# Channel attention layer followed by dilated local attention on four images

A Trainium2 kernel in Tile, and a series of changes to it. Each change is traced through the code, then its result is given.

`first_pass` walks each image in 32 blocks of four rows: TensorE projects into PSUM, ScalarE copies the result into a 12-row `ring`, the depthwise taps run one block behind, and a Gram matrix accumulates in `gram`; its softmax and the pooled gate are folded into `mix` and `bias`. `second_pass` takes images in pairs and runs a skewed loop of `NB + 4` trips: trip `i` does `conv_v(i)`, `layer0(i - 1)`, `position(i - 2)` and `qkv(i - 2)`, and attends for block `a = i - 4`. Four 12-row rings, `uring`, `hring`, `kring` and `vring`, carry rows between these stages, so a slot is rewritten three blocks after it was filled. VectorE forms key and value products, TensorE sums scores through `pick` and spreads weights through `spread`, and GpSimd fills reflected borders. Tracked reads and writes of each buffer keep conflicting accesses in the order of the code.

## The inputs

The reference program's inputs, by name, type and shape:

~~~text
x: float32 [4, 192, 128, 128]
L0_conv_w_qkv: float32 [768, 192, 1, 1]
L0_conv_w_dw: float32 [768, 1, 3, 3]
L0_conv_w_proj: float32 [192, 192, 1, 1]
L0_conv_w_fc1: float32 [12, 192, 1, 1]
L0_conv_b_fc1: float32 [12]
L0_conv_w_fc2: float32 [192, 12, 1, 1]
L0_conv_b_fc2: float32 [192]
L0_conv_temperature: float32 [8, 1, 1]
L1_conv_pos_w: float32 [192, 1, 3, 3]
L1_conv_pos_b: float32 [192]
L1_conv_qkv_w: float32 [576, 192]
L1_conv_proj_w: float32 [192, 192]
~~~

## The kernel

This version passes the check below.

~~~python
from contextlib import ExitStack
import concourse.bass as bass
import concourse.tile as tile
from concourse import mybir
from concourse._compat import with_exitstack
F32 = mybir.dt.float32
AF = mybir.ActivationFunctionType
ALU = mybir.AluOpType
AX = mybir.AxisListType
B, C, H, W = 4, 192, 128, 128
HEADS0 = 8
CH0 = C // HEADS0
RED = 12
NPX = H * W
HALF = 96
G = 64
NG = 3
RB = 4
NB = H // RB
PX = RB * W
RING = 12
NT = 9
HD1 = 32
NS = NG * NT * 4
def segments(row, n=RB):
    out, done = [], 0
    while done < n:
        slot = (row + done) % RING
        length = min(n - done, RING - slot)
        out.append((slot, length, done))
        done += length
    return out
def dwconv_taps(nc, out, ring, w, row, start, side=None):
    slot = row % RING
    start(out, ring[:, slot : slot + RB, 1 : W + 1])
    done = [4]
    if side is not None:
        for t in (3, 5):
            term = rows3(side())
            nc.scalar.activation(term, ring[:, slot : slot + RB, t - 3 : t - 3 + W], AF.Copy, scale=w[:, t : t + 1])
            nc.gpsimd.tensor_add(out, out, term)
            done.append(t)
    for t in range(NT):
        if t in done:
            continue
        dy, dx = t // 3 - 1, t % 3
        for slot, n, o in segments(row + dy):
            nc.vector.scalar_tensor_tensor(
                out[:, o : o + n, :],
                ring[:, slot : slot + n, dx : dx + W],
                w[:, t : t + 1],
                out[:, o : o + n, :],
                ALU.mult,
                ALU.add,
            )
def rows3(t):
    return t.rearrange("p (r w) -> p r w", w=W)
@with_exitstack
def channel_attention_then_dilated_attention(ctx: ExitStack, tc: tile.TileContext, d, out: bass.AP):
    nc = tc.nc
    x = d["x"]
    const = ctx.enter_context(tc.tile_pool(name="const", bufs=1))
    dram = ctx.enter_context(tc.tile_pool(name="dram", bufs=2, space=bass.MemoryType.DRAM))
    def load(pool, name):
        t = pool.tile(list(d[name].shape), F32, tag=name, name=name)
        nc.sync.dma_start(t, d[name])
        return t
    ident = load(const, "ident")
    mixes, biases = [], []
    for p in range(B // 2):
        mix = const.tile([128, NG, NG, 128], F32, tag=f"mix{p}", name=f"mix{p}")
        nc.gpsimd.memset(mix, 0.0)
        mixes.append(mix)
        biases.append(const.tile([128, NG], F32, tag=f"bias{p}", name=f"bias{p}"))
    first_pass(tc, d, x, load, dram, ident, mixes, biases)
    second_pass(tc, d, x, load, ident, mixes, biases, out)
def first_pass(tc, d, x, load, dram, ident, mixes, biases):
    nc = tc.nc
    with ExitStack() as ctx:
        wts = ctx.enter_context(tc.tile_pool(name="p1w", bufs=1))
        rings = ctx.enter_context(tc.tile_pool(name="p1r", bufs=1))
        xs_p = ctx.enter_context(tc.tile_pool(name="p1x", bufs=4))
        qk_p = ctx.enter_context(tc.tile_pool(name="p1q", bufs=6))
        tr_p = ctx.enter_context(tc.tile_pool(name="p1t", bufs=6))
        junk_p = ctx.enter_context(tc.tile_pool(name="p1j", bufs=2))
        side_p = ctx.enter_context(tc.tile_pool(name="p1z", bufs=6))
        st = ctx.enter_context(tc.tile_pool(name="p1s", bufs=2))
        ps_u = ctx.enter_context(tc.tile_pool(name="p1pu", bufs=3, space=bass.MemoryType.PSUM))
        ps_t = ctx.enter_context(tc.tile_pool(name="p1pt", bufs=3, space=bass.MemoryType.PSUM))
        ps_g = ctx.enter_context(tc.tile_pool(name="p1pg", bufs=2, space=bass.MemoryType.PSUM))
        wqk, dwqk = load(wts, "wqk"), load(wts, "dwqk")
        wl, dwl = load(wts, "wl"), load(wts, "dwl")
        wprojT, wprojI = load(wts, "wprojT"), load(wts, "eye")
        fc1T, bfc1, fc2T, bfc2 = (load(wts, n) for n in ("fc1T", "bfc1", "fc2T", "bfc2"))
        tempr, mask = load(wts, "tempr"), load(wts, "mask")
        nc.vector.tensor_add(wprojI, wprojI, wprojT)
        ring = rings.tile([128, 3, RING, W + 2], F32, tag="ring", name="ring")
        nc.gpsimd.memset(ring, 0.0)
        attn = rings.tile([HALF, 2, C], F32, tag="attn", name="attn")
        nc.gpsimd.memset(attn, 0.0)
        def first_tap(mt):
            def start(o, i):
                nc.scalar.activation(o, i, AF.Copy, scale=dwqk[:, mt, 4:5])
            return start
        def side():
            return side_p.tile([128, PX], F32, tag="side", name="side")
        for b in range(B):
            gram = st.tile([HALF, 2, HALF], F32, tag="gram", name=f"gram{b}")
            ssq = st.tile([128, 3, NB], F32, tag="ssq", name=f"ssq{b}")
            xsum = st.tile([HALF, 2, NB], F32, tag="xsum", name=f"xsum{b}")
            xcol = st.tile([HALF, 2, 2, H], F32, tag="xcol", name=f"xcol{b}")
            xrow = st.tile([HALF, 2, 3], F32, tag="xrow", name=f"xrow{b}")
            nc.gpsimd.memset(gram, 0.0)
            nc.gpsimd.memset(xrow, 0.0)
            if b:
                nc.gpsimd.memset(ring[:, :, RING - 1, :], 0.0)
            for i in range(NB + 1):
                if i < NB:
                    xt = xs_p.tile([HALF, 2, PX], F32, tag="xt", name=f"xt{b}_{i}")
                    nc.sync.dma_start(
                        xt, x[b, :, i * RB : (i + 1) * RB, :].rearrange("(s p) h w -> p s (h w)", p=HALF)
                    )
                    slot = i * RB % RING
                    for mt in range(3):
                        pu = ps_u.tile([128, PX], F32, tag="pu", name=f"pu{b}_{i}_{mt}")
                        for s in range(2):
                            nc.tensor.matmul(
                                pu, wqk[:, s, mt * 128 : (mt + 1) * 128], xt[:, s, :], start=s == 0, stop=s == 1
                            )
                        nc.scalar.copy(ring[:, mt, slot : slot + RB, 1 : W + 1], rows3(pu))
                    for s in range(2):
                        junk = junk_p.tile([128, PX], F32, tag="junk", name=f"jx{b}_{i}_{s}")
                        nc.scalar.activation(junk[:HALF], xt[:, s, :], AF.Copy, accum_out=xsum[:, s, i : i + 1])
                        nc.gpsimd.tensor_copy(
                            xcol[:, s, :, i * RB : (i + 1) * RB].rearrange("p c r -> p r c"),
                            rows3(xt[:, s, :])[:, :, 0 : W : W - 1],
                        )
                    if i == 0:
                        nc.vector.tensor_reduce(xrow[:, :, 2:3], xt[:, :, 0:W], AX.X, ALU.add)
                    if i == NB - 1:
                        nc.vector.tensor_reduce(xrow[:, :, 0:1], xt[:, :, PX - W : PX], AX.X, ALU.add)
                if i == 0:
                    continue
                j = i - 1
                if i == NB:
                    nc.gpsimd.memset(ring[:, :, H % RING, :], 0.0)
                qks = []
                for mt in range(3):
                    qk = qk_p.tile([128, PX], F32, tag="qk", name=f"qk{b}_{j}_{mt}")
                    dwconv_taps(nc, rows3(qk), ring[:, mt], dwqk[:, mt, :], j * RB, first_tap(mt), side)
                    junk = junk_p.tile([128, PX], F32, tag="junk", name=f"jq{b}_{j}_{mt}")
                    nc.scalar.activation(junk, qk, AF.Square, accum_out=ssq[:, mt, j : j + 1])
                    qks.append(qk)
                pg = ps_g.tile([HALF, 2, HALF], F32, tag="pg", name=f"pg{b}_{j}")
                qkTs = []
                for r in range(RB):
                    pt = ps_t.tile([128, 3, 128], F32, tag="pt", name=f"pt{b}_{j}_{r}")
                    for mt in range(3):
                        nc.tensor.transpose(pt[:, mt, :], qks[mt][:, r * W : (r + 1) * W], ident)
                    qkT = tr_p.tile([128, 2 * C], F32, tag="qkT", name=f"qkT{b}_{j}_{r}")
                    nc.scalar.copy(qkT, pt.rearrange("p m c -> p (m c)"))
                    qkTs.append(qkT)
                for s in range(2):
                    for r in range(RB):
                        nc.tensor.matmul(
                            pg[:, s, :],
                            qkTs[r][:, s * HALF : (s + 1) * HALF],
                            qkTs[r][:, C + s * HALF : C + (s + 1) * HALF],
                            start=r == 0,
                            stop=r == RB - 1,
                        )
                nc.vector.tensor_add(gram, gram, pg)
            small = lambda shape, name: st.tile(shape, F32, tag=name, name=f"{name}{b}")
            p0 = (b % 2) * G
            mix, bias = mixes[b // 2], biases[b // 2]
            rn = small([128, 3], "rn")
            nc.vector.reduce_sum(rn, ssq, axis=AX.X)
            nc.scalar.activation(rn, rn, AF.Sqrt)
            nc.vector.tensor_scalar_max(rn, rn, 1e-12)
            nc.vector.reciprocal(rn, rn)
            rnd = dram.tile([2 * C], F32, tag="rnd", name=f"rnd{b}")
            nc.sync.dma_start(rnd.rearrange("(m p) -> p m", p=128), rn)
            rq = small([HALF, 2], "rq")
            rk = small([HALF, C], "rk")
            nc.sync.dma_start(rq, rnd[0:C].rearrange("(s p) -> p s", p=HALF))
            nc.sync.dma_start(rk, rnd[C : 2 * C].unsqueeze(0).to_broadcast([HALF, C]))
            nc.vector.tensor_mul(rq, rq, tempr)
            for s in range(2):
                a = small([HALF, HALF], "a")
                nc.vector.scalar_tensor_tensor(
                    a, gram[:, s, :], rq[:, s : s + 1], rk[:, s * HALF : (s + 1) * HALF], ALU.mult, ALU.mult
                )
                nc.vector.tensor_add(a, a, mask)
                nm, sm = small([HALF, 1], "nm"), small([HALF, 1], "sm")
                nc.vector.tensor_reduce(nm, a, AX.X, ALU.max, negate=True)
                nc.scalar.activation(a, a, AF.Exp, bias=nm, accum_out=sm)
                nc.vector.reciprocal(sm, sm)
                nc.vector.tensor_scalar_mul(attn[:, s, s * HALF : (s + 1) * HALF], a, sm)
            for k in range(NG):
                pm = ps_u.tile([128, PX], F32, tag="pu", name=f"pm{b}_{k}")
                for s in range(2):
                    nc.tensor.matmul(
                        pm[p0 : p0 + G, :C],
                        attn[:, s, k * G : (k + 1) * G],
                        wprojT[:, s, :],
                        start=s == 0,
                        stop=s == 1,
                    )
                nc.vector.tensor_copy(
                    mix[p0 : p0 + G, k, :, p0 : p0 + G], pm[p0 : p0 + G, :C].rearrange("p (m o) -> p m o", o=G)
                )
            tot = small([HALF, 2], "tot")
            nc.vector.reduce_sum(tot, xsum, axis=AX.X)
            col = small([HALF, 2, 2], "col")
            nc.vector.reduce_sum(col, xcol, axis=AX.X)
            reach = small([HALF, 2, 3, 3], "reach")
            cut = small([HALF, 2, 3, 2], "cut")
            nc.vector.tensor_sub(reach[:, :, :, 1], tot.unsqueeze(2).to_broadcast([HALF, 2, 3]), xrow)
            for e, c in enumerate((1, 0)):
                nc.vector.tensor_copy(cut[:, :, :, e], col[:, :, c : c + 1].to_broadcast([HALF, 2, 3]))
                nc.vector.tensor_sub(cut[:, :, 0, e], cut[:, :, 0, e], xcol[:, :, c, H - 1])
                nc.vector.tensor_sub(cut[:, :, 2, e], cut[:, :, 2, e], xcol[:, :, c, 0])
                nc.vector.tensor_sub(reach[:, :, :, 2 * e], reach[:, :, :, 1], cut[:, :, :, e])
            pool = small([HALF, 2], "pool")
            pl = ps_g.tile([HALF, 2, HALF], F32, tag="pg", name=f"pl{b}")
            for m in range(2):
                for s in range(2):
                    nc.tensor.matmul(
                        pl[:, m, :NT],
                        wl[:, s, m * HALF : (m + 1) * HALF],
                        reach[:, s].rearrange("p y x -> p (y x)"),
                        start=s == 0,
                        stop=s == 1,
                    )
            lt = small([HALF, 2, NT], "lt")
            nc.vector.tensor_mul(lt, pl[:, :, :NT], dwl)
            nc.vector.reduce_sum(pool, lt, axis=AX.X)
            nc.vector.tensor_scalar_mul(pool, pool, 1.0 / NPX)
            pf = ps_g.tile([HALF, 2, HALF], F32, tag="pg", name=f"pf{b}")
            for s in range(2):
                nc.tensor.matmul(pf[:RED, 0, 0:1], fc1T[:, s, :], pool[:, s : s + 1], start=s == 0, stop=s == 1)
            hid = small([RED, 1], "hid")
            nc.vector.tensor_scalar(hid, pf[:RED, 0, 0:1], bfc1, 0.0, ALU.add, ALU.max)
            pf2 = ps_g.tile([HALF, 2, HALF], F32, tag="pg", name=f"pf2{b}")
            for m in range(2):
                nc.tensor.matmul(
                    pf2[:, m, 0:1], fc2T[:, m * HALF : (m + 1) * HALF], hid, start=True, stop=True
                )
            gate, sig = small([HALF, 2], "gate"), small([HALF, 2], "sig")
            nc.vector.tensor_add(gate, pf2[:, :, 0], bfc2)
            nc.scalar.activation(sig, gate, AF.Sigmoid)
            nc.vector.tensor_mul(gate, gate, sig)
            pb = ps_t.tile([128, 3, 128], F32, tag="pt", name=f"pb{b}")
            for m in range(NG):
                for s in range(2):
                    nc.tensor.matmul(
                        pb[p0 : p0 + G, m, 0:1],
                        wprojI[:, s, m * G : (m + 1) * G],
                        gate[:, s : s + 1],
                        start=s == 0,
                        stop=s == 1,
                    )
            nc.vector.tensor_copy(bias[p0 : p0 + G, :], pb[p0 : p0 + G, :, 0])
def second_pass(tc, d, x, load, ident, mixes, biases, out):
    nc = tc.nc
    with ExitStack() as ctx:
        wts = ctx.enter_context(tc.tile_pool(name="p2w", bufs=1))
        rings = ctx.enter_context(tc.tile_pool(name="p2r", bufs=1))
        xp = ctx.enter_context(tc.tile_pool(name="p2x", bufs=3))
        w4 = ctx.enter_context(tc.tile_pool(name="p2a", bufs=4))
        w3 = ctx.enter_context(tc.tile_pool(name="p2b", bufs=3))
        w2 = ctx.enter_context(tc.tile_pool(name="p2c", bufs=2))
        w1 = ctx.enter_context(tc.tile_pool(name="p2d", bufs=1))
        ps_c = ctx.enter_context(tc.tile_pool(name="p2pc", bufs=2, space=bass.MemoryType.PSUM))
        ps_e = ctx.enter_context(tc.tile_pool(name="p2pe", bufs=3, space=bass.MemoryType.PSUM))
        ps_s = ctx.enter_context(tc.tile_pool(name="p2ps", bufs=1, space=bass.MemoryType.PSUM))
        wv, wp, wqkv, wo = (load(wts, n) for n in ("wv", "wp", "wqkv", "wo"))
        dwv, posw, posb = (load(wts, n) for n in ("dwv", "posw", "posb"))
        pick, spread = load(wts, "pick"), load(wts, "spread")
        nc.vector.tensor_scalar_add(posw[:, :, 4], posw[:, :, 4], 1.0)
        uring = rings.tile([128, NG, RING, W + 2], F32, tag="uring", name="uring")
        hring = rings.tile([128, NG, RING, W + 2], F32, tag="hring", name="hring")
        kring = rings.tile([128, NG, RING, W + 6], F32, tag="kring", name="kring")
        vring = rings.tile([128, NG, RING, W + 6], F32, tag="vring", name="vring")
        nc.gpsimd.memset(uring, 0.0)
        nc.gpsimd.memset(hring, 0.0)
        def mm3(ps, w, m, rhs, start=True, stop=True):
            for k in range(NG):
                nc.tensor.matmul(ps, w[:, k, m, :], rhs[k], start=start and k == 0, stop=stop and k == NG - 1)
        for p in range(B // 2):
            mix, bias = mixes[p], biases[p]
            xts, qs = {}, {}
            if p:
                nc.gpsimd.memset(uring[:, :, RING - 1, :], 0.0)
                nc.gpsimd.memset(hring[:, :, RING - 1, :], 0.0)
            def conv_v(i):
                xt = xp.tile([128, NG, PX], F32, tag="xt", name=f"x{p}_{i}")
                for im in range(2):
                    nc.sync.dma_start(
                        xt[im * G : (im + 1) * G],
                        x[2 * p + im, :, i * RB : (i + 1) * RB, :].rearrange("(g c) h w -> c g (h w)", c=G),
                    )
                xts[i] = [xt[:, k, :] for k in range(NG)]
                slot = i * RB % RING
                for m in range(NG):
                    pc = ps_c.tile([128, PX], F32, tag="pc", name=f"pu{p}_{i}_{m}")
                    mm3(pc, wv, m, xts[i])
                    nc.scalar.copy(uring[:, m, slot : slot + RB, 1 : W + 1], rows3(pc))
                if i == NB - 1:
                    nc.gpsimd.memset(uring[:, :, H % RING, :], 0.0)
            def layer0(i):
                vs = []
                for g in range(NG):
                    v = w3.tile([128, PX], F32, tag="v", name=f"v{p}_{i}_{g}")
                    dwconv_taps(
                        nc,
                        rows3(v),
                        uring[:, g],
                        dwv[:, g, :],
                        i * RB,
                        lambda o, a, g=g: nc.scalar.activation(o, a, AF.Copy, scale=dwv[:, g, 4:5]),
                    )
                    vs.append(v)
                xt = xts.pop(i)
                slot = i * RB % RING
                for m in range(NG):
                    pc = ps_c.tile([128, PX], F32, tag="pc", name=f"ph{p}_{i}_{m}")
                    mm3(pc, wp, m, xt, stop=False)
                    mm3(pc, mix, m, vs, start=False)
                    nc.scalar.activation(
                        hring[:, m, slot : slot + RB, 1 : W + 1], rows3(pc), AF.Identity, bias=bias[:, m : m + 1]
                    )
                if i == NB - 1:
                    nc.gpsimd.memset(hring[:, :, H % RING, :], 0.0)
            def position(i):
                ys = []
                for g in range(NG):
                    y = w4.tile([128, PX], F32, tag="y", name=f"y{p}_{i}_{g}")
                    dwconv_taps(
                        nc,
                        rows3(y),
                        hring[:, g],
                        posw[:, g, :],
                        i * RB,
                        lambda o, a, g=g: nc.scalar.activation(
                            o, a, AF.Identity, bias=posb[:, g : g + 1], scale=posw[:, g, 4:5]
                        ),
                    )
                    ys.append(y)
                return ys
            def qkv(i, ys):
                slot = i * RB % RING
                q = w2.tile([128, NG, PX], F32, tag="q", name=f"q{p}_{i}")
                qs[i] = q
                for g in range(NG):
                    pad = g + 1
                    for which, ring in ((0, None), (1, kring), (2, vring)):
                        pc = ps_c.tile([128, PX], F32, tag="pc", name=f"pq{p}_{i}_{g}_{which}")
                        mm3(pc, wqkv, which * NG + g, ys)
                        if ring is None:
                            nc.scalar.copy(q[:, g, :], pc)
                            continue
                        rows = ring[:, g, slot : slot + RB, :]
                        nc.scalar.copy(rows[:, :, 3 : 3 + W], rows3(pc))
                        nc.gpsimd.tensor_copy(rows[:, :, 3 - pad : 3], rows[:, :, 3 + pad : 3 : -1])
                        nc.gpsimd.tensor_copy(
                            rows[:, :, 3 + W : 3 + W + pad], rows[:, :, W + 1 : W + 1 - pad : -1]
                        )
                        cols = slice(3 - pad, 3 + W + pad)
                        if i == 0:
                            for r in range(1, pad + 1):
                                nc.gpsimd.tensor_copy(ring[:, g, RING - r, cols], ring[:, g, r, cols])
            def reflect_below():
                for g in range(NG):
                    pad = g + 1
                    cols = slice(3 - pad, 3 + W + pad)
                    for ring in (kring, vring):
                        for r in range(1, pad + 1):
                            nc.gpsimd.tensor_copy(
                                ring[:, g, (H - 1 + r) % RING, cols], ring[:, g, (H - 1 - r) % RING, cols]
                            )
            def windows(ring, i, g, t):
                dil = g + 1
                dy, dx = (t // 3 - 1) * dil, (t % 3 - 1) * dil
                for slot, n, o in segments(i * RB + dy):
                    yield ring[:, g, slot : slot + n, 3 + dx : 3 + dx + W], slice(o * W, (o + n) * W)
            def scores(i):
                q = qs.pop(i)
                sc = ps_s.tile([128, PX], F32, tag="sc", name=f"sc{p}_{i}")
                for n in range(NG * NT):
                    g, t = divmod(n, NT)
                    prod = w3.tile([128, PX], F32, tag="prod", name=f"prod{p}_{i}_{n}")
                    for win, px in windows(kring, i, g, t):
                        nc.vector.tensor_mul(rows3(prod[:, px]), rows3(q[:, g, px]), win)
                    nc.tensor.matmul(
                        sc[:NS, :],
                        pick[:, NS - 4 - 4 * n : 2 * NS - 4 - 4 * n],
                        prod,
                        start=n == 0,
                        stop=n == NG * NT - 1,
                    )
                s_sb = w1.tile([NS, PX], F32, tag="s_sb", name=f"s{p}_{i}")
                nc.scalar.copy(s_sb, sc[:NS, :])
                return s_sb
            def softmax(i, s_sb):
                st = ps_s.tile([128, RB, NS], F32, tag="st", name=f"st{p}_{i}")
                for r in range(RB):
                    nc.tensor.transpose(st[:, r, :], s_sb[:, r * W : (r + 1) * W], ident[:NS, :NS])
                nh = RB * NG
                e = w2.tile([128, RB, NS], F32, tag="e", name=f"e{p}_{i}")
                mx = w2.tile([128, nh, 4], F32, tag="mx", name=f"mx{p}_{i}")
                sm = w2.tile([128, nh, 4], F32, tag="sm", name=f"sm{p}_{i}")
                by_tap = lambda a: a.rearrange("p r (g t f) -> p (r g) t f", t=NT, f=4)
                over = lambda a: a.rearrange("p r (g t f) -> p (r g) f t", t=NT, f=4)
                wide = lambda a: a.unsqueeze(2).to_broadcast([128, nh, NT, 4])
                nc.vector.tensor_reduce(mx, over(st), AX.X, ALU.max)
                nc.vector.tensor_sub(by_tap(e), by_tap(st), wide(mx))
                nc.scalar.activation(e, e, AF.Exp, scale=HD1**-0.5)
                nc.vector.reduce_sum(sm, over(e), axis=AX.X)
                nc.vector.reciprocal(sm, sm)
                nc.vector.tensor_mul(by_tap(e), by_tap(e), wide(sm))
                return e
            def weights(i, e):
                pe = ps_s.tile([128, PX], F32, tag="pe", name=f"pe{p}_{i}")
                for r in range(RB):
                    nc.tensor.transpose(pe[:NS, r * W : (r + 1) * W], e[:, r, :], ident)
                e_sb = w1.tile([NS, PX], F32, tag="e_sb", name=f"e_sb{p}_{i}")
                nc.scalar.copy(e_sb, pe[:NS, :])
                return e_sb
            def mixed(i, e_sb):
                accs = []
                for g in range(NG):
                    acc = w4.tile([128, PX], F32, tag="acc", name=f"acc{p}_{i}_{g}")
                    for t in range(NT):
                        n = g * NT + t
                        ex = ps_e.tile([128, PX], F32, tag="ex", name=f"ex{p}_{i}_{n}")
                        nc.tensor.matmul(ex, spread[:, n, :], e_sb, start=True, stop=True)
                        term = acc
                        if t:
                            term = w3.tile([128, PX], F32, tag="term", name=f"term{p}_{i}_{n}")
                        for win, px in windows(vring, i, g, t):
                            nc.vector.tensor_mul(rows3(term[:, px]), rows3(ex[:, px]), win)
                        if t:
                            nc.gpsimd.tensor_add(acc, acc, term)
                    accs.append(acc)
                for m in range(NG):
                    pc = ps_c.tile([128, PX], F32, tag="pc", name=f"po{p}_{i}_{m}")
                    mm3(pc, wo, m, accs)
                    o = w3.tile([128, PX], F32, tag="o", name=f"o{p}_{i}_{m}")
                    nc.scalar.copy(o, pc)
                    for im in range(2):
                        nc.sync.dma_start(
                            out[2 * p + im, m * G : (m + 1) * G, i * RB : (i + 1) * RB, :].rearrange(
                                "c h w -> c (h w)"
                            ),
                            o[im * G : (im + 1) * G, :],
                        )
            for i in range(NB + 4):
                a = i - 4
                if i < NB:
                    conv_v(i)
                if a == NB - 1:
                    reflect_below()
                if a >= 0:
                    s_sb = scores(a)
                    e = softmax(a, s_sb)
                if 0 <= i - 1 < NB:
                    layer0(i - 1)
                if a >= 0:
                    e_sb = weights(a, e)
                ys = position(i - 2) if 0 <= i - 2 < NB else None
                if a >= 0:
                    mixed(a, e_sb)
                if ys is not None:
                    qkv(i - 2, ys)
def _shapes_only():
    import numpy as np
    f = np.float32
    head = np.arange(HALF) // CH0
    eye = np.eye(C, dtype=f).reshape(2, HALF, C).transpose(1, 0, 2)
    pick = np.zeros((128, 2 * NS - 4), f)
    pick[np.arange(128), NS - 4 + np.arange(128) // HD1] = 1
    spread = np.zeros((NS, NG * NT, 128), f)
    for row in range(NS):
        spread[row, row // 4, row % 4 * HD1 : (row % 4 + 1) * HD1] = 1
    return {
        "ident": np.eye(128, dtype=f),
        "mask": np.where(head[:, None] == head[None, :], 0.0, -1e30).astype(f),
        "eye": eye,
        "pick": pick,
        "spread": spread,
    }
def _laid_out(inputs):
    import numpy as np
    a = {k: np.asarray(v) for k, v in inputs.items()}
    wq = a["L0_conv_w_qkv"][:, :, 0, 0]
    dw = a["L0_conv_w_dw"][:, 0].reshape(4 * C, NT)
    wproj = a["L0_conv_w_proj"][:, :, 0, 0]
    w1 = a["L1_conv_qkv_w"]
    def halves(w):
        return w.reshape(2, HALF, -1).transpose(1, 0, 2)
    def twice(w):
        g = w.reshape(NG, G, -1).transpose(1, 0, 2)
        return np.concatenate([g, g])
    def pair(w):
        m = w.shape[0] // G
        t = w.reshape(m, G, NG, G).transpose(3, 2, 0, 1)
        z = np.zeros((2, G, NG, m, 2, G), w.dtype)
        z[0, :, :, :, 0] = t
        z[1, :, :, :, 1] = t
        return z.reshape(128, NG, m, 128)
    out = {
        "x": a["x"],
        "wqk": halves(wq[: 2 * C].T),
        "dwqk": dw[: 2 * C].reshape(3, 128, NT).transpose(1, 0, 2),
        "wl": halves(wq[3 * C :].T),
        "dwl": halves(dw[3 * C :]),
        "wprojT": halves(wproj.T),
        "fc1T": halves(a["L0_conv_w_fc1"][:, :, 0, 0].T),
        "bfc1": a["L0_conv_b_fc1"].reshape(RED, 1),
        "fc2T": a["L0_conv_w_fc2"][:, :, 0, 0].T,
        "bfc2": a["L0_conv_b_fc2"].reshape(2, HALF).T,
        "tempr": np.repeat(a["L0_conv_temperature"].reshape(-1), CH0).reshape(2, HALF).T,
        "wv": pair(wq[2 * C : 3 * C]),
        "dwv": twice(dw[2 * C : 3 * C]),
        "wp": pair(wproj),
        "posw": twice(a["L1_conv_pos_w"].reshape(C, NT)),
        "posb": twice(a["L1_conv_pos_b"].reshape(C, 1))[:, :, 0],
        "wqkv": pair(w1),
        "wo": pair(a["L1_conv_proj_w"]),
        **_shapes_only(),
    }
    return {k: np.ascontiguousarray(v) for k, v in out.items()}
def build(arrays):
    import concourse.bacc as bacc
    nc = bacc.Bacc("TRN2", target_bir_lowering=False, num_devices=1)
    d = {
        n: nc.dram_tensor(f"in_{n}", a.shape, mybir.dt.from_np(a.dtype), kind="ExternalInput").ap()
        for n, a in arrays.items()
    }
    out = nc.dram_tensor("out_0", (B, C, H, W), F32, kind="ExternalOutput").ap()
    with tile.TileContext(nc) as tc:
        channel_attention_then_dilated_attention(tc, d, out)
    return nc
def kernel(**inputs):
    from concourse.bass_utils import run_bass_kernel_spmd
    arrays = _laid_out(inputs)
    nc = build(arrays)
    r = run_bass_kernel_spmd(nc, [{f"in_{n}": v for n, v in arrays.items()}], core_ids=[0])
    return r.results[0]["out_0"]
~~~

## The check

Each version is built for the chip and then run in the instruction-level simulator with its race detector on. The run must end, and the outputs must be finite and agree with the reference within bounds. A version can fail by a data race (a PSUM bank conflict among them), a semaphore race, a deadlock, NaN or inf, wrong values, a read of memory that it has not written, or a refusal by the build. The simulator fills memory that was never written with NaN and refuses most reads of bytes that still belong to an earlier tile. Tile gives a tile its slot at its first write; tiles of one tag take their slots in the order in which the code first writes them, while other ready work may be reordered; a deadlock over slots is found when the kernel is built.

## Change 1, to the kernel above

~~~diff
--- before.py
+++ after.py
@@ -433,8 +433,10 @@
                     acc = w4.tile([128, PX], F32, tag="acc", name=f"acc{p}_{i}_{g}")
                     for t in range(NT):
                         n = g * NT + t
+                        q0 = n // 8 * 32
+                        q1 = min(q0 + 32, NS)
                         ex = ps_e.tile([128, PX], F32, tag="ex", name=f"ex{p}_{i}_{n}")
-                        nc.tensor.matmul(ex, spread[:, n, :], e_sb, start=True, stop=True)
+                        nc.tensor.matmul(ex, spread[q0:q1, n % 8, :], e_sb[q0:q1, :], start=True, stop=True)
                         term = acc
                         if t:
                             term = w3.tile([128, PX], F32, tag="term", name=f"term{p}_{i}_{n}")
~~~

The change contracts each weight-spreading matmul in `mixed` over one group of up to 32 rows, taking `spread[q0:q1, n % 8, :]` and `e_sb[q0:q1, :]` instead of all `NS` rows. Two things are to be checked: whether `spread`, as `_shapes_only` lays it out, holds the selector for tap `n` at that index, and whether both operand slices start on legal, matching partitions.

`_shapes_only` builds `np.zeros((NS, NG * NT, 128), f)` and sets ones at `spread[row, row // 4, ...]`, so a row is non-zero in one entry only, `row // 4`, out of 27. For `n = 3` the slice takes rows 0 to 31 and entry 3, whose ones stand in rows 12 to 15, as wanted. For `n = 8` it takes rows 32 to 63 and entry 0. Those rows have their ones in entries 8 to 15, and entry 0 has ones only in rows 0 to 3. The selector is all zeros, and the same holds for every `n` from 8 to 26.

`q0` is 0, 32, 64 or 96, and the last slice ends at 108 for both operands. The Trainium skill's page "TensorE: Matmul & The Clock Gate" allows exactly these starts, so the partitions are legal and match.

Nineteen of the 27 `ex` tiles are therefore zero. `acc` is zero for `g = 1` and `g = 2`, `g = 0` loses tap 8, and `wo` mixes the loss into every output channel.

Verdict: it gives wrong values.

Result: the version gave wrong values.

~~~text
output 0 (4, 192, 128, 128): relative error 8.170e-01 (under 2e-2 is asked for); farthest at (1, 176, 111, 127): 0.14063094556331635 for 0.7113271951675415
~~~

## Change 2, to the kernel above

This one passes the check and is taken as given; a later change starts from it.

~~~diff
--- before.py
+++ after.py
@@ -83,7 +83,6 @@
         qk_p = ctx.enter_context(tc.tile_pool(name="p1q", bufs=6))
         tr_p = ctx.enter_context(tc.tile_pool(name="p1t", bufs=6))
         junk_p = ctx.enter_context(tc.tile_pool(name="p1j", bufs=2))
-        side_p = ctx.enter_context(tc.tile_pool(name="p1z", bufs=6))
         st = ctx.enter_context(tc.tile_pool(name="p1s", bufs=2))
         ps_u = ctx.enter_context(tc.tile_pool(name="p1pu", bufs=3, space=bass.MemoryType.PSUM))
         ps_t = ctx.enter_context(tc.tile_pool(name="p1pt", bufs=3, space=bass.MemoryType.PSUM))
@@ -102,8 +101,6 @@
             def start(o, i):
                 nc.scalar.activation(o, i, AF.Copy, scale=dwqk[:, mt, 4:5])
             return start
-        def side():
-            return side_p.tile([128, PX], F32, tag="side", name="side")
         for b in range(B):
             gram = st.tile([HALF, 2, HALF], F32, tag="gram", name=f"gram{b}")
             ssq = st.tile([128, 3, NB], F32, tag="ssq", name=f"ssq{b}")
@@ -147,7 +144,7 @@
                 qks = []
                 for mt in range(3):
                     qk = qk_p.tile([128, PX], F32, tag="qk", name=f"qk{b}_{j}_{mt}")
-                    dwconv_taps(nc, rows3(qk), ring[:, mt], dwqk[:, mt, :], j * RB, first_tap(mt), side)
+                    dwconv_taps(nc, rows3(qk), ring[:, mt], dwqk[:, mt, :], j * RB, first_tap(mt))
                     junk = junk_p.tile([128, PX], F32, tag="junk", name=f"jq{b}_{j}_{mt}")
                     nc.scalar.activation(junk, qk, AF.Square, accum_out=ssq[:, mt, j : j + 1])
                     qks.append(qk)
@@ -311,7 +308,7 @@
             def layer0(i):
                 vs = []
                 for g in range(NG):
-                    v = w3.tile([128, PX], F32, tag="v", name=f"v{p}_{i}_{g}")
+                    v = w4.tile([128, PX], F32, tag="v", name=f"v{p}_{i}_{g}")
                     dwconv_taps(
                         nc,
                         rows3(v),
@@ -433,8 +430,10 @@
                     acc = w4.tile([128, PX], F32, tag="acc", name=f"acc{p}_{i}_{g}")
                     for t in range(NT):
                         n = g * NT + t
+                        q0 = n // 8 * 32
+                        q1 = min(q0 + 32, NS)
                         ex = ps_e.tile([128, PX], F32, tag="ex", name=f"ex{p}_{i}_{n}")
-                        nc.tensor.matmul(ex, spread[:, n, :], e_sb, start=True, stop=True)
+                        nc.tensor.matmul(ex, spread[q0:q1, n % 8, :], e_sb[q0:q1, :], start=True, stop=True)
                         term = acc
                         if t:
                             term = w3.tile([128, PX], F32, tag="term", name=f"term{p}_{i}_{n}")
@@ -480,9 +479,9 @@
     eye = np.eye(C, dtype=f).reshape(2, HALF, C).transpose(1, 0, 2)
     pick = np.zeros((128, 2 * NS - 4), f)
     pick[np.arange(128), NS - 4 + np.arange(128) // HD1] = 1
-    spread = np.zeros((NS, NG * NT, 128), f)
-    for row in range(NS):
-        spread[row, row // 4, row % 4 * HD1 : (row % 4 + 1) * HD1] = 1
+    spread = np.zeros((128, 8, 128), f)
+    for row in range(128):
+        spread[row, row % 32 // 4, row % 4 * HD1 : (row % 4 + 1) * HD1] = 1
     return {
         "ident": np.eye(128, dtype=f),
         "mask": np.where(head[:, None] == head[None, :], 0.0, -1e30).astype(f),
~~~

## Change 3, to the kernel above

~~~diff
--- before.py
+++ after.py
@@ -459,8 +459,6 @@
                 a = i - 4
                 if i < NB:
                     conv_v(i)
-                if a == NB - 1:
-                    reflect_below()
                 if a >= 0:
                     s_sb = scores(a)
                     e = softmax(a, s_sb)
~~~

The change removes the call to `reflect_below` that preceded `scores` for the last row block. Two things are to be checked: whether the slots that `windows` reads for rows past `H - 1` hold the reflected rows when `scores(NB - 1)` and `mixed(NB - 1)` run, and whether the top reflection written in `qkv` stays in its slots until its last read.

Block 31 covers rows 124 to 127, and in `windows` the lower taps add `dy = g + 1`, so they reach rows 128, 129 and 130. `segments` maps these to slots 8, 9 and 10. `qkv(29)`, in trip 31, fills slots 8 to 11 with rows 116 to 119. `qkv(30)` then fills slots 0 to 3 and `qkv(31)`, in trip 33, slots 4 to 7. `scores(31)` and `mixed(31)` run in trip 35, when slots 8 to 10 still hold rows 116 to 118. The reflection calls for rows 126, 125 and 124 there.

The top reflection goes to slots 11, 10 and 9 in `qkv(0)`, trip 2. `scores(0)` and `mixed(0)` read it in trip 4, and `qkv(2)`, which rewrites slots 8 to 11, stands after `mixed(0)` in that trip. The top holds.

The stale slots are written memory, so nothing is refused. Query row 127 for `g = 0`, rows 126 and 127 for `g = 1`, and rows 125 to 127 for `g = 2` attend to wrong keys and values in every image.

Verdict: it gives wrong values.

Result: the version gave wrong values.

~~~text
output 0 (4, 192, 128, 128): relative error 8.876e-02 (under 2e-2 is asked for); farthest at (3, 10, 127, 100): 0.13965526223182678 for 0.48986735939979553
~~~

## Change 4, on top of change 2

This one passes the check and is taken as given; a later change starts from it.

~~~diff
--- before.py
+++ after.py
@@ -30,18 +30,10 @@
         out.append((slot, length, done))
         done += length
     return out
-def dwconv_taps(nc, out, ring, w, row, start, side=None):
-    slot = row % RING
-    start(out, ring[:, slot : slot + RB, 1 : W + 1])
-    done = [4]
-    if side is not None:
-        for t in (3, 5):
-            term = rows3(side())
-            nc.scalar.activation(term, ring[:, slot : slot + RB, t - 3 : t - 3 + W], AF.Copy, scale=w[:, t : t + 1])
-            nc.gpsimd.tensor_add(out, out, term)
-            done.append(t)
+def dwconv_taps(nc, out, ring, w, row, start):
+    start(out, ring[:, row % RING : row % RING + RB, 1 : W + 1])
     for t in range(NT):
-        if t in done:
+        if t == 4:
             continue
         dy, dx = t // 3 - 1, t % 3
         for slot, n, o in segments(row + dy):
~~~

## Change 5, on top of change 4

~~~diff
--- before.py
+++ after.py
@@ -359,15 +359,11 @@
                         if i == 0:
                             for r in range(1, pad + 1):
                                 nc.gpsimd.tensor_copy(ring[:, g, RING - r, cols], ring[:, g, r, cols])
-            def reflect_below():
-                for g in range(NG):
-                    pad = g + 1
-                    cols = slice(3 - pad, 3 + W + pad)
-                    for ring in (kring, vring):
-                        for r in range(1, pad + 1):
-                            nc.gpsimd.tensor_copy(
-                                ring[:, g, (H - 1 + r) % RING, cols], ring[:, g, (H - 1 - r) % RING, cols]
-                            )
+                        if i == NB - 1:
+                            for r in range(1, pad + 1):
+                                nc.gpsimd.tensor_copy(
+                                    ring[:, g, (H - 1 + r) % RING, cols], ring[:, g, (H - 1 - r) % RING, cols]
+                                )
             def windows(ring, i, g, t):
                 dil = g + 1
                 dy, dx = (t // 3 - 1) * dil, (t % 3 - 1) * dil
@@ -450,8 +446,6 @@
                 a = i - 4
                 if i < NB:
                     conv_v(i)
-                if a == NB - 1:
-                    reflect_below()
                 if a >= 0:
                     s_sb = scores(a)
                     e = softmax(a, s_sb)
~~~

The change moves the bottom reflection of `kring` and `vring` from `reflect_below` into `qkv`, under `i == NB - 1`. Two things are to be checked: whether the source rows `H - 1 - r` are complete, padding columns included, when they are copied, and whether the rows previously held in slots `(H - 1 + r) % RING` have had their last read by `scores` and `mixed` before then.

In `qkv(31)`, each ring and group first receives rows 124 to 127 in slots 4 to 7 by `nc.scalar.copy`. The two GpSimd copies then fill the columns left and right of them. The new copies follow and read rows 126, 125 and 124, slots 6, 5 and 4, over `cols`, exactly the columns just filled. Tracked dependencies order them, so the sources are complete.

The destinations are slots 8, 9 and 10, which hold rows 116, 117 and 118 of block 29. `qkv(31)` runs in trip 33, after `mixed(29)`. Block 30 is attended in trip 34. For `g = 2` its upper taps have `dy = -3` and read rows 117 to 120, slots 9, 10, 11 and 0. By then slot 9 holds row 125 and slot 10 holds row 124. For `g = 0` only slot 8 is overwritten, while block 30 reads back to row 119 in slot 11. For `g = 1` slots 8 and 9 are overwritten, while it reads back to row 118 in slot 10.

So with `g = 2`, query rows 120 and 121 use rows 125 and 124 in place of 117 and 118, in keys and values alike.

Verdict: it gives wrong values.

Result: the version gave wrong values.

~~~text
output 0 (4, 192, 128, 128): relative error 5.084e-02 (under 2e-2 is asked for); farthest at (2, 187, 120, 127): -0.43331530690193176 for -0.17315688729286194
~~~

## Change 6, to the kernel above

~~~diff
--- before.py
+++ after.py
@@ -102,8 +102,6 @@
             def start(o, i):
                 nc.scalar.activation(o, i, AF.Copy, scale=dwqk[:, mt, 4:5])
             return start
-        def side():
-            return side_p.tile([128, PX], F32, tag="side", name="side")
         for b in range(B):
             gram = st.tile([HALF, 2, HALF], F32, tag="gram", name=f"gram{b}")
             ssq = st.tile([128, 3, NB], F32, tag="ssq", name=f"ssq{b}")
@@ -147,7 +145,7 @@
                 qks = []
                 for mt in range(3):
                     qk = qk_p.tile([128, PX], F32, tag="qk", name=f"qk{b}_{j}_{mt}")
-                    dwconv_taps(nc, rows3(qk), ring[:, mt], dwqk[:, mt, :], j * RB, first_tap(mt), side)
+                    dwconv_taps(nc, rows3(qk), ring[:, mt], dwqk[:, mt, :], j * RB, first_tap(mt))
                     junk = junk_p.tile([128, PX], F32, tag="junk", name=f"jq{b}_{j}_{mt}")
                     nc.scalar.activation(junk, qk, AF.Square, accum_out=ssq[:, mt, j : j + 1])
                     qks.append(qk)
~~~

The change stops passing `side` to `dwconv_taps` in the first pass and deletes that helper, while the `side_p` pool stays open. Two things are to be checked: whether `dwconv_taps` applies taps 3 and 5 in its main loop when `side` is `None`, and whether a pool from which no tile is taken is accepted by the build.

`dwconv_taps` has the default `side=None`, and then `done` is `[4]`. The main loop skips only `t = 4`. For `t = 3` it has `dy = 0, dx = 0`, and for `t = 5` it has `dy = 0, dx = 2`. `row` is `j * RB`, so `row % RING` is 0, 4 or 8 and `segments(row)` yields one run of four rows. `scalar_tensor_tensor` multiplies columns `0:W` and `2:W + 2` by `w[:, t : t + 1]` and adds into `out`. These are the columns and weights that the removed path used. `out` was first written by `start`, and each later tap reads and writes it, so the sum is kept in order and all nine taps enter once.

`side_p` is still opened with `bufs=6`. A pool's slots are counted per tag and sized by the largest tile of the tag, and a tile gets its slot at its first write. With no tag in the pool there is no slot to place, no byte of SBUF to reserve and no release to wait for. The pool closes with the `ExitStack` like the others, so the build has nothing to refuse.

Verdict: it passes the check.

Result: the version passed the check.
